# A change to a kernel

A Trainium2 kernel in Tile for eight cores. Each change is traced through the code before it is run; then its result is given, and at the end why.

## The inputs

From the reference program:

~~~python
kernel_name = 'mk_adaln_d1_jaxref_r8_e93e4c'
_drawn_inputs = setup_float32
def setup_float32(seed: int=0):
    np.random.seed(seed)
    _w = jnp.asarray
    def _L0_attn_setup():
        import jax, jax.numpy as jnp
        import numpy as np
        B, T, D = (4, 512, 128)
        EPS = 1e-06
        key = jax.random.key(0)
        ks = jax.random.split(key, 9)
        s = 0.02
        f32 = jnp.float32
        return {'x_seq': jax.random.normal(ks[0], (B, T, D), f32), 'W_q': jax.random.normal(ks[1], (D, D), f32) * s, 'b_q': jax.random.normal(ks[2], (D,), f32) * s, 'W_k': jax.random.normal(ks[3], (D, D), f32) * s, 'b_k': jax.random.normal(ks[4], (D,), f32) * s, 'W_v': jax.random.normal(ks[5], (D, D), f32) * s, 'b_v': jax.random.normal(ks[6], (D,), f32) * s, 'W_a': jax.random.normal(ks[7], (D, D), f32) * s, 'b_a': jax.random.normal(ks[8], (D,), f32) * s}
    _L0_attn_in = _L0_attn_setup()
    def _L0_ffn_setup():
        import jax, jax.numpy as jnp
        import numpy as np
        B, S, D, H, E, K = (4, 128, 128, 256, 8, 2)
        key = jax.random.key(0)
        ks = jax.random.split(key, 5)
        s = 0.02
        return {'x': jax.random.normal(ks[0], (B, S, D), jnp.float32), 'W1': jax.random.normal(ks[1], (E, H, D), jnp.float32) * s, 'b1': jnp.zeros((E, H), jnp.float32), 'W2': jax.random.normal(ks[2], (E, D, H), jnp.float32) * s, 'b2': jnp.zeros((E, D), jnp.float32), 'Wg': jax.random.normal(ks[3], (E, D), jnp.float32) * s, 'bg': jnp.zeros((E,), jnp.float32)}
    _L0_ffn_in = _L0_ffn_setup()
    _L0_c = _w((lambda *s: np.random.randn(*s).astype(np.float32) * 0.05)(16, 128))
    _L0_wmod = _w((lambda *s: np.random.randn(*s).astype(np.float32) * 0.05)(128, 6 * 128) * 128 ** (-0.5))
    _d = {'L0_attn_x_seq': _L0_attn_in['x_seq'], 'L0_attn_W_q': _L0_attn_in['W_q'], 'L0_attn_b_q': _L0_attn_in['b_q'], 'L0_attn_W_k': _L0_attn_in['W_k'], 'L0_attn_b_k': _L0_attn_in['b_k'], 'L0_attn_W_v': _L0_attn_in['W_v'], 'L0_attn_b_v': _L0_attn_in['b_v'], 'L0_attn_W_a': _L0_attn_in['W_a'], 'L0_attn_b_a': _L0_attn_in['b_a'], 'L0_ffn_W1': _L0_ffn_in['W1'], 'L0_ffn_b1': _L0_ffn_in['b1'], 'L0_ffn_W2': _L0_ffn_in['W2'], 'L0_ffn_b2': _L0_ffn_in['b2'], 'L0_ffn_Wg': _L0_ffn_in['Wg'], 'L0_ffn_bg': _L0_ffn_in['bg'], 'L0_c': _L0_c, 'L0_wmod': _L0_wmod}
    _x0 = _d['L0_attn_x_seq']
    _d['L0_attn_x_seq'] = jax.random.normal(jax.random.fold_in(jax.random.key(0), 1), (16, 256, 128), dtype=_x0.dtype)
    del _x0
    return _d
def setup_float32(seed=0):
    import zlib
    import numpy as np
    out = dict(_drawn_inputs(seed))
    spreads = {'L0_ffn_b1': (0.0, 0.8), 'L0_ffn_b2': (0.0, 0.456), 'L0_ffn_bg': (0.0, 0.717)}
    factors = {'L0_attn_W_q': 8.0,
     'L0_attn_b_q': 48.165,
     'L0_attn_W_k': 8.0,
     'L0_attn_b_k': 60.669,
     'L0_attn_W_v': 6.253,
     'L0_attn_b_v': 8.0,
     'L0_attn_W_a': 8.0,
     'L0_attn_b_a': 8.0,
     'L0_ffn_W1': 7.168,
     'L0_ffn_W2': 5.469,
     'L0_ffn_Wg': 3.318}
    for name, (base, spread) in spreads.items():
        noise = np.random.default_rng([zlib.crc32(name.encode()), seed]).standard_normal(out[name].shape)
        drawn = base * np.exp(spread * noise) if base else spread * noise
        out[name] = jnp.asarray(drawn.astype(out[name].dtype))
    for name, factor in factors.items():
        out[name] = (out[name] * factor).astype(out[name].dtype)
    return out
def setup_inputs():
    return {k: jnp.asarray(v).astype(jnp.bfloat16) for k, v in setup_float32(0).items()}
~~~

## The kernel

This version passes the check below.

~~~python
import concourse.bass as bass
import concourse.tile as tile
from concourse import mybir
from concourse.libnrt import ArmIdentity, get_dma_mask_from_physical
F32 = mybir.dt.float32
BF16 = mybir.dt.bfloat16
U32 = mybir.dt.uint32
ALU = mybir.AluOpType
ACT = mybir.ActivationFunctionType
CORES = ("core_a", "core_b", "hbm")
NARMS = 128
def input_shard_spec():
    return {
        "L0_attn_x_seq": (CORES, None, None),
        "L0_c": (CORES, None),
        "L0_ffn_W1": (CORES, None, None),
        "L0_ffn_W2": (CORES, None, None),
    }
def chip_ranks(arm):
    base = arm.logical - arm.logical % 8
    got = {}
    for k in range(NARMS):
        a = ArmIdentity(k, n=NARMS)
        if base <= a.logical < base + 8:
            got[a.logical - base] = a
    return got
def kernel(tc, ins, outs):
    nc = tc.nc
    E = mybir.EngineType
    with (
        tc.tile_pool(name="sb", bufs=1) as sb,
        tc.tile_pool(name="hp", bufs=4) as hp,
        tc.tile_pool(name="psm", bufs=4, space=bass.MemoryType.PSUM) as psm,
        tc.tile_pool(name="psw", bufs=2, space=bass.MemoryType.PSUM) as psw,
        tc.tile_pool(name="psa", bufs=1, space=bass.MemoryType.PSUM) as psa,
    ):
        with tc.manual_schedule(engines={E.PE, E.Activation, E.DVE, E.Pool}):
            emit(tc, nc, ins, outs[0], sb, hp, psm, psw, psa)
def emit(tc, nc, ins, out_d, sb, hp, psm, psw, psa):
    v, s, g, pe, sy = nc.vector, nc.scalar, nc.gpsimd, nc.tensor, nc.sync
    B = range(2)
    def pair(shape, dt, nm):
        return [sb.tile(shape, dt, name=f"{nm}{b}") for b in B]
    x = sb.tile([128, 2, 2, 128], BF16, name="x")
    cT = sb.tile([128, 2], BF16, name="cT")
    wmod = sb.tile([128, 768], BF16, name="wmod")
    wat = {n: sb.tile([128, 128], BF16, name="w" + n) for n in "akqv"}
    bat = {n: sb.tile([128, 1], BF16, name="b" + n) for n in "akqv"}
    w1 = sb.tile([128, 2, 128], BF16, name="w1")
    w2 = sb.tile([128, 256], BF16, name="w2")
    wg = sb.tile([128, 8], BF16, name="wg")
    b1 = sb.tile([128, 8, 2], BF16, name="b1")
    b2 = sb.tile([8, 128], BF16, name="b2")
    bgb = sb.tile([128, 8], BF16, name="bgb")
    sy.dma_start(out=x[:], in_=ins["L0_attn_x_seq"][:, :, :].rearrange("b (p j) d -> p b j d", j=2))
    sy.dma_start(out=cT[:], in_=ins["L0_c"][:, :].rearrange("b d -> d b"))
    sy.dma_start(out=wmod[:], in_=ins["L0_wmod"][:, :])
    for n in "akq":
        sy.dma_start(out=wat[n][:], in_=ins[f"L0_attn_W_{n}"][:, :])
    def bias(n):
        sy.dma_start(out=bat[n][:], in_=ins[f"L0_attn_b_{n}"][:].unsqueeze(1))
    bias("a")
    sy.dma_start(out=w1[:], in_=ins["L0_ffn_W1"][:, :, :].rearrange("e (p c) d -> p (e c) d", c=2))
    sy.dma_start(out=w2[:], in_=ins["L0_ffn_W2"][:, :, :].rearrange("e o h -> o (e h)"))
    bias("k")
    bias("q")
    sy.dma_start(out=wat["v"][:], in_=ins["L0_attn_W_v"][:, :])
    bias("v")
    sy.dma_start(out=wg[:], in_=ins["L0_ffn_Wg"][:, :].rearrange("e d -> d e"))
    sy.dma_start(out=bgb[:], in_=ins["L0_ffn_bg"][:].unsqueeze(0).to_broadcast([128, 8]))
    sy.dma_start(out=b1[:], in_=ins["L0_ffn_b1"][:, :].rearrange("e (p c) -> p e c", c=2))
    sy.dma_start(out=b2[:], in_=ins["L0_ffn_b2"][:, :])
    dz = sb.tile([128, 128], BF16, name="dz")
    v.memset(dz[:], 0.0)
    warm = sb.tile([1, 1], F32, name="warm")
    v.memset(warm[:], 1.0)
    s.activation(warm[:], warm[:], ACT.Sqrt)
    epst = sb.tile([128, 1], F32, name="epst")
    v.memset(epst[:], 1e-5)
    idb = sb.tile([128, 128], BF16, name="idb")
    g.memset(idb[:], 0.0)
    g.affine_select(out=idb[:], in_=idb[:], compare_op=ALU.not_equal, fill=1.0, base=0,
                    pattern=[[-1, 128]], channel_multiplier=1)
    einv = sb.tile([128, 2], F32, name="einv")
    v.memset(einv[:], 0.36787944117144233)
    mhalf = sb.tile([128, 2], F32, name="mhalf")
    v.memset(mhalf[:], -0.5)
    moda = sb.tile([128, 6, 2], F32, name="moda")
    v.memset(moda[:], 0.0)
    v.memset(moda[:, 1:5:3, :], 1.0)
    mask = sb.tile([128, 384], BF16, name="mask")
    v.memset(mask[:], 1.0)
    onesb = sb.tile([1, 128], BF16, name="onesb")
    v.memset(onesb[:], 1.0)
    ones128 = sb.tile([128, 128], F32, name="ones128")
    v.memset(ones128[:], 1.0)
    va = pair([128, 2, 129], BF16, "va")
    sc = pair([128, 512], BF16, "sc")
    every = pair([128, 8, 256], BF16, "every")
    wall = sb.tile([128, 8, 4, 128], BF16, name="wall")
    for b in B:
        v.memset(va[b][:, :, 128:129], 1.0)
        v.memset(sc[b][:, 0:128], 0.0)
    v.memset(every[0][:], 0.0)
    idf = sb.tile([128, 128], F32, name="idf")
    g.memset(idf[:], 0.0)
    g.affine_select(out=idf[:], in_=idf[:], compare_op=ALU.not_equal, fill=1.0, base=0,
                    pattern=[[-1, 128]], channel_multiplier=1)
    for o in (0, 128):
        g.affine_select(out=mask[:, o:o + 128], in_=mask[:, o:o + 128], compare_op=ALU.is_ge, fill=0.0,
                        base=0, pattern=[[1, 128]], channel_multiplier=-1)
    iot = sb.tile([128, 8], U32, name="iot")
    g.iota(iot[:], pattern=[[1, 8]], base=0, channel_multiplier=0)
    bank = psa.tile([128, 512], F32, name="bank", tag="a")
    def warm_pe(n):
        for _ in range(n):
            pe.matmul(bank[:, 256:384], lhsT=dz[:], rhs=dz[:], start=True, stop=True)
    def ln_tiles(nm):
        return (sb.tile([128, 2, 6], F32, name="st" + nm), sb.tile([128, 2, 2], F32, name="mv" + nm),
                sb.tile([128, 2], F32, name="rs" + nm))
    def bn(ln, src, j):
        v.bn_stats(ln[0][:, j, :], src[:, j, :])
    def aggr(ln):
        for j in B:
            v.bn_aggr(ln[1][:, j, :], ln[0][:, j, :])
    def rstd_pool(ln):
        v.tensor_scalar(ln[2][:], ln[1][:, :, 1], 1e-5, None, ALU.add)
        g.tensor_tensor(ln[2][:], ln[2][:], mhalf[:], ALU.pow)
    def ln_apply(dst, src, ln):
        for j in B:
            v.tensor_scalar(dst[:, j, :], src[:, j, :], ln[1][:, j, 0:1], ln[2][:, j:j + 1], ALU.subtract, ALU.mult)
    lnA = [ln_tiles(f"a{b}") for b in B]
    lnB = [ln_tiles(f"b{b}") for b in B]
    xn = pair([128, 2, 128], BF16, "xn")
    hT = pair([128, 256], BF16, "hT")
    A = pair([128, 256], F32, "A")
    kT = pair([128, 256], BF16, "kT")
    qT = pair([128, 256], BF16, "qT")
    G = pair([128, 256], F32, "G")
    wk = pair([128, 256], BF16, "wk")
    x2 = pair([128, 2, 128], F32, "x2")
    rd = pair([128, 2], F32, "rd")
    xm = pair([128, 2, 128], F32, "xm")
    h2b = pair([128, 256], BF16, "h2b")
    h2f = pair([128, 256], F32, "h2f")
    comb = pair([128, 2, 8], F32, "comb")
    combT = pair([8, 256], BF16, "combT")
    gbb = sb.tile([128, 2, 2, 128], F32, name="gbb")
    mod = sb.tile([128, 6, 2], F32, name="mod")
    wT = sb.tile([128, 3, 128], BF16, name="wT")
    wmine = sb.tile([128, 4, 128], BF16, name="wmine")
    wv = sb.tile([128, 256], BF16, name="wv")
    sg = sb.tile([128, 2], F32, name="sg")
    silu = sb.tile([128, 2], BF16, name="silu")
    ph, pa, pkq, psc, pn, ph2, pl = ([None, None] for _ in range(7))
    warm_pe(30)
    g.tensor_tensor(sg[:], einv[:], cT[:], ALU.pow)
    for j in B:
        bn(lnA[0], x[:, 0], j)
    aggr(lnA[0])
    s.activation(lnA[0][2][:], lnA[0][1][:, :, 1], ACT.Sqrt, bias=epst[:])
    s.activation(warm[:], warm[:], ACT.Sigmoid)
    v.tensor_scalar(sg[:], sg[:], 1.0, None, ALU.add)
    bn(lnA[1], x[:, 1], 0)
    v.reciprocal(sg[:], sg[:])
    v.reciprocal(lnA[0][2][:], lnA[0][2][:])
    v.tensor_tensor(silu[:], sg[:], cT[:], ALU.mult)
    pm = psa.tile([128, 6, 2], F32, name="pm", tag="s")
    for j in range(6):
        pe.matmul(pm[:, j, :], lhsT=wmod[:, j * 128:(j + 1) * 128], rhs=silu[:], start=True, stop=True)
    pw = psw.tile([128, 3, 128], BF16, name="pw", tag="w")
    for i, n in enumerate("akq"):
        pe.transpose(pw[:, i, :], wat[n][:], idb[:])
    s.activation(wT[:], pw[:], ACT.Copy)
    def lnT(b):
        ph[b] = psm.tile([128, 2, 128], BF16, name="ph", tag="m")
        for j in B:
            pe.transpose(ph[b][:, j, :], xn[b][:, j, :], idb[:])
    def hview(b):
        return hT[b][:].rearrange("d (p j) -> d j p", j=2)
    ln_apply(xn[0], x[:, 0], lnA[0])
    lnT(0)
    bn(lnA[1], x[:, 1], 1)
    v.tensor_tensor(mod[:], pm[:], moda[:], ALU.add)
    aggr(lnA[1])
    rstd_pool(lnA[1])
    v.tensor_scalar(hview(0), ph[0][:], mod[:, 1, 0:1], mod[:, 0, 0:1], ALU.mult, ALU.add)
    gate = sb.tile([128, 4, 2], F32, name="gate")
    sgn = sb.tile([128, 2, 2], F32, name="sgn")
    gm = sb.tile([128, 2, 2], F32, name="gm")
    dga = sb.tile([128, 2, 128], BF16, name="dga")
    dgb = sb.tile([128, 2, 2, 128], F32, name="dgb")
    gv = mod[:, 2::3, :]
    v.tensor_scalar(sgn[:], gv, 0.0, 2.0, ALU.is_ge, ALU.mult)
    v.scalar_tensor_tensor(gm[:], gv, -1.0, gv, ALU.mult, ALU.max)
    v.tensor_scalar(gm[:], gm[:], 0.25, None, ALU.max)
    v.scalar_tensor_tensor(gate[:, 0:2, :], sgn[:], -1.0, gm[:], ALU.add, ALU.mult)
    for b in B:
        v.tensor_scalar(dga[:, b, :], idb[:], gate[:, 0, b:b + 1], None, ALU.mult)
    bvb = sb.tile([128, 128], BF16, name="bvb")
    g.tensor_copy(bvb[:], bat["v"][:].to_broadcast([128, 128]))
    g.memset(every[1][:], 0.0)
    def proj_a(b):
        pa[b] = psm.tile([128, 256], F32, name="pa", tag="m")
        pe.matmul(pa[b][:], lhsT=wT[:, 0, :], rhs=hT[b][:], start=True, stop=True)
        s.activation(A[b][:], pa[b][:], ACT.Sigmoid, bias=bat["a"][:])
    def proj_kq(b):
        pkq[b] = psm.tile([128, 2, 256], F32, name="pkq", tag="m")
        for i in B:
            pe.matmul(pkq[b][:, i, :], lhsT=wT[:, 1 + i, :], rhs=hT[b][:], start=True, stop=True)
    def evac_k(b):
        s.activation(kT[b][:], pkq[b][:, 0, :], ACT.Relu, bias=bat["k"][:])
    def evac_q(b):
        s.activation(qT[b][:], pkq[b][:, 1, :], ACT.Relu, bias=bat["q"][:])
    def eps(b):
        v.tensor_scalar(A[b][:], A[b][:], 1e-6, None, ALU.add)
    def scan(b):
        rv = A[b][:, ::-1]
        v.tensor_tensor_scan(G[b][:, ::-1], rv, rv, 1.0, ALU.mult, ALU.bypass)
    def wkmul(b):
        v.tensor_tensor(wk[b][:], kT[b][:], G[b][:], ALU.mult)
    def scores(b):
        psc[b] = psm.tile([128, 384], F32, name="psc", tag="m")
        pe.matmul(psc[b][:, 0:128], lhsT=wk[b][:, 128:256], rhs=qT[b][:, 128:256], start=True, stop=True)
        pe.matmul(psc[b][:, 128:384], lhsT=wk[b][:, 0:128], rhs=qT[b][:], start=True, stop=True)
    def values(b):
        pv = psw.tile([128, 2, 128], F32, name="pv", tag="w")
        bs = slice(b * 128, (b + 1) * 128)
        for k in B:
            pe.matmul(pv[:, k, :], lhsT=hT[b][:, k * 128:(k + 1) * 128], rhs=wv[:, bs], start=True, stop=False)
            pe.matmul(pv[:, k, :], lhsT=bvb[:], rhs=dga[:, b, :], start=False, stop=True)
        s.activation(va[b][:, :, 0:128], pv[:], ACT.Copy)
    def masked(b):
        v.tensor_tensor(sc[b][:, 128:512], psc[b][:], mask[:], ALU.mult)
    def numer(b):
        pn[b] = psm.tile([128, 2, 129], F32, name="pn", tag="m")
        for j in B:
            pe.matmul(pn[b][:, j, :], lhsT=sc[b][:, 256 + j:512:2], rhs=va[b][:, 0, :], start=True, stop=False)
            pe.matmul(pn[b][:, j, :], lhsT=sc[b][:, j:256:2], rhs=va[b][:, 1, :], start=False, stop=True)
    def denom(b):
        v.tensor_scalar(rd[b][:], pn[b][:, :, 128], 1e-6, None, ALU.add)
        v.reciprocal(rd[b][:], rd[b][:])
    def resid(b, j):
        v.scalar_tensor_tensor(x2[b][:, j, :], pn[b][:, j, 0:128], rd[b][:, j:j + 1], x[:, b, j, :],
                               ALU.mult, ALU.add)
    def gate_rows():
        pgb = psa.tile([128, 4, 128], F32, name="pgb", tag="s")
        pe.matmul(pgb[:].rearrange("p i d -> p (i d)"), lhsT=ones128[:],
                  rhs=dgb[:].rearrange("p i b d -> p (i b d)"), start=True, stop=True)
        s.activation(gbb[:], pgb[:].rearrange("p (i b) d -> p i b d", i=2), ACT.Copy)
    def own_expert():
        pT = psw.tile([128, 4, 128], BF16, name="pT", tag="w")
        w2v = w2[:].rearrange("o (p c) -> o c p", c=2)
        for c in B:
            pe.transpose(pT[:, c, :], w1[:, c, :], idb[:])
            pe.transpose(pT[:, 2 + c, :], w2v[:, c, :], idb[:])
        v.tensor_copy(wmine[:], pT[:])
    def wv_fold():
        pwv = psw.tile([128, 256], F32, name="pwv", tag="w")
        pe.matmul(pwv[:], lhsT=wat["v"][:], rhs=dga[:].rearrange("p b d -> p (b d)"), start=True, stop=True)
        s.activation(wv[:], pwv[:], ACT.Copy)
    warm_pe(6)
    proj_a(0)
    proj_kq(0)
    evac_k(0)
    evac_q(0)
    wv_fold()
    ln_apply(xn[1], x[:, 1], lnA[1])
    warm_pe(6)
    lnT(1)
    s.activation(hview(1), ph[1][:], ACT.Identity, scale=mod[:, 1, 1:2], bias=mod[:, 0, 1:2])
    eps(0)
    scan(0)
    values(0)
    wkmul(0)
    own_expert()
    proj_a(1)
    proj_kq(1)
    scores(0)
    masked(0)
    warm_pe(6)
    v.reciprocal(gate[:, 2:4, :], gate[:, 0:2, :])
    with tc.collective(replica_groups=[list(range(8))], shared_outs=[wall[:]], sems=1) as cc:
        inc = cc.remote_dma_broadcast_einops(wall[:].rearrange("p e k d -> p e (k d)"),
                                             wmine[:].rearrange("p k d -> p (k d)"), remote_sem=cc.sems[0],
                                             repeat="R p f -> S p R f")
        g.tensor_scalar(A[1][:], A[1][:], 1e-6, None, ALU.add)
        for i in B:
            g.tensor_scalar(dgb[:, 1 - i, 0, :], idf[:], gate[:, 3 - 2 * i, 0:1], None, ALU.mult)
        numer(0)
        denom(0)
        evac_k(1)
        evac_q(1)
        resid(0, 0)
        resid(0, 1)
        bn(lnB[0], x2[0], 0)
        bn(lnB[0], x2[0], 1)
        aggr(lnB[0])
        rstd_pool(lnB[0])
        scan(1)
        wkmul(1)
        warm_pe(16)
        values(1)
        scores(1)
        warm_pe(8)
        for i in B:
            g.tensor_scalar(dgb[:, 1 - i, 1, :], idf[:], gate[:, 3 - 2 * i, 1:2], None, ALU.mult)
        cc.wait_inc(cc.sems[0], inc, acquire=[wall[:]])
    def ln2_tr(b):
        ph2[b] = psm.tile([128, 2, 128], F32, name="ph2", tag="m")
        for j in B:
            pe.transpose(ph2[b][:, j, :], xm[b][:, j, :], idf[:])
        h2v = ph2[b][:].rearrange("d j p -> d (j p)")
        if b == 0:
            s.activation(h2b[b][:], h2v, ACT.Identity, scale=mod[:, 4, b:b + 1], bias=mod[:, 3, b:b + 1])
            v.tensor_scalar(h2f[b][:], h2v, mod[:, 4, b:b + 1], mod[:, 3, b:b + 1], ALU.mult, ALU.add)
        else:
            s.activation(h2f[b][:], h2v, ACT.Identity, scale=mod[:, 4, b:b + 1], bias=mod[:, 3, b:b + 1])
            g.tensor_copy(h2b[b][:], h2f[b][:])
    wgT = sb.tile([128, 8], F32, name="wgT")
    b1f = sb.tile([128, 8, 2], F32, name="b1f")
    lg = pair([128, 2, 8], F32, "lg")
    mx = pair([128, 2, 8], F32, "mx")
    ix = pair([128, 2, 8], U32, "ix")
    dl = pair([128, 2, 2], F32, "dl")
    tw = pair([128, 2, 2], F32, "tw")
    eq = pair([128, 2, 2, 8], F32, "eq")
    def logits(b):
        pl[b] = psa.tile([128, 2, 8], F32, name="pl", tag="s")
        for j in (1, 0):
            pe.matmul(pl[b][:, j, :], lhsT=h2f[b][:, j * 128:(j + 1) * 128], rhs=wgT[:], start=True, stop=True)
    def top2(b):
        v.tensor_tensor(lg[b][:], pl[b][:], bgb[:].unsqueeze(1).to_broadcast([128, 2, 8]), ALU.add)
        for j in B:
            v.max(mx[b][:, j, :], lg[b][:, j, :])
        v.tensor_tensor(dl[b][:], mx[b][:, :, 0:2], mx[b][:, :, 0:2][:, :, ::-1], ALU.subtract)
        s.activation(tw[b][:], dl[b][:], ACT.Sigmoid)
        for j in B:
            v.max_index(ix[b][:, j, :], mx[b][:, j, :], lg[b][:, j, :])
        v.tensor_tensor(eq[b][:], iot[:].unsqueeze(1).unsqueeze(1).to_broadcast([128, 2, 2, 8]),
                        ix[b][:, :, 0:2].unsqueeze(3).to_broadcast([128, 2, 2, 8]), ALU.is_equal)
    def combine(b):
        v.tensor_tensor(eq[b][:], eq[b][:], tw[b][:].unsqueeze(3).to_broadcast([128, 2, 2, 8]), ALU.mult)
        v.tensor_tensor(comb[b][:], eq[b][:, :, 0, :], eq[b][:, :, 1, :], ALU.add)
    def combine_tr(b):
        pct = psa.tile([8, 256], F32, name="pct", tag="s")
        for j in B:
            pe.transpose(pct[:, j * 128:(j + 1) * 128], comb[b][:, j, :], idf[:])
        s.activation(combT[b][:], pct[:], ACT.Copy)
    mine = pair([128, 2, 128], BF16, "mine")
    x2g = pair([128, 2, 128], F32, "x2g")
    acc = [None, None]
    pz, he, py, pd = {}, {}, {}, {}
    ON_DVE = ((0, 1), (1, 1), (1, 3), (1, 5))
    def z(b, e):
        pz[b, e] = psm.tile([128, 2, 256], F32, name="pz", tag="m")
        for c in B:
            pe.matmul(pz[b, e][:, c, :], lhsT=wall[:, e, c, :], rhs=h2b[b][:], start=True, stop=True)
    def act(b, e):
        he[b, e] = hp.tile([128, 2, 256], BF16, name="he")
        for c in B:
            if (b, e) in ON_DVE:
                v.tensor_scalar(he[b, e][:, c, :], pz[b, e][:, c, :], b1f[:, e, c:c + 1], 0.0, ALU.add, ALU.max)
            else:
                s.activation(he[b, e][:, c, :], pz[b, e][:, c, :], ACT.Relu, bias=b1f[:, e, c:c + 1])
    def y(b, e):
        i = e % 2
        if i == 0:
            py[b, e // 2] = psw.tile([128, 2, 2, 128], F32, name="py", tag="w")
        for j in B:
            for c in B:
                pe.matmul(py[b, e // 2][:, i, j, :], lhsT=he[b, e][:, c, j * 128:(j + 1) * 128],
                          rhs=wall[:, e, 2 + c, :], start=(c == 0), stop=(c == 1))
    def scale(b, q):
        pd[b, q] = hp.tile([128, 2, 2, 128], BF16, name="pd")
        cv = comb[b][:, :, 2 * q:2 * q + 2].rearrange("p j e -> p e j")
        v.tensor_tensor(pd[b, q][:], py[b, q][:], cv.unsqueeze(3).to_broadcast([128, 2, 2, 128]), ALU.mult)
    def fold_x2(b):
        g.tensor_tensor(x2g[b][:], x2[b][:], gbb[:, 1, b:b + 1, :].to_broadcast([128, 2, 128]), ALU.mult)
    def acc_first(b):
        acc[b] = bank[:, 0:256].rearrange("p (j d) -> p j d", j=2)
        pe.matmul(acc[b].rearrange("p j d -> p (j d)"), lhsT=idf[:], rhs=x2g[b][:].rearrange("p j d -> p (j d)"),
                  start=True, stop=False)
        for j in B:
            pe.matmul(acc[b][:, j, :], lhsT=combT[b][:, j * 128:(j + 1) * 128], rhs=b2[:], start=False, stop=False)
    def acc_pd(b, q):
        for i in B:
            pe.matmul(acc[b].rearrange("p j d -> p (j d)"), lhsT=idb[:],
                      rhs=pd[b, q][:, i].rearrange("p j d -> p (j d)"), start=False, stop=(q == 3 and i == 1))
    def send(b):
        v.tensor_tensor(mine[b][:], acc[b], gbb[:, 0, b:b + 1, :].to_broadcast([128, 2, 128]), ALU.mult)
        with tc.collective(replica_groups=[list(range(8))], shared_outs=[every[b][:]], sems=1,
                           alternate_barrier_sems=True) as cc:
            recv = cc.sems[0]
            for arm in tc.SwitchCoreId([mybir.EngineType.Pool], n=NARMS):
                ranks = chip_ranks(arm)
                me = arm.logical % 8
                dst = ranks[0]
                if me == 0:
                    total = sum(bin(get_dma_mask_from_physical(ranks[r].pa.phys, dst.pa.phys)).count("1")
                                for r in range(1, 8))
                    cc.wait_entry_barrier(synchronizes=[every[b][:]])
                    cc.wait_inc(recv, total, acquire=[every[b][:]])
                else:
                    cc.remote_dma(every[b][:, me, :], mine[b][:].rearrange("p j d -> p (j d)"),
                                  remote_sem=recv, pid=dst.pa.pnc, routing_id=dst.pa.rid,
                                  dma_engine_mask=get_dma_mask_from_physical(arm.pa.phys, dst.pa.phys))
        ov = out_d[:, :, :].rearrange("(r b) (p j) d -> b p r (j d)", b=2, j=2)[b]
        sy.dma_start(out=ov[:, 1:8, :], in_=every[b][:, 1:8, :])
        sy.dma_start(out=ov[:, 0, :], in_=mine[b][:].rearrange("p j d -> p (j d)"))
    def ln_apply_pool(dst, src, ln):
        for j in B:
            g.tensor_scalar(dst[:, j, :], src[:, j, :], ln[1][:, j, 0:1], ln[2][:, j:j + 1], ALU.subtract, ALU.mult)
    ln_apply(xm[0], x2[0], lnB[0])
    ln2_tr(0)
    masked(1)
    for n in range(3):
        z(0, n)
    v.tensor_copy(b1f[:], b1[:])
    v.tensor_copy(wgT[:], wg[:])
    logits(0)
    act(0, 0)
    act(0, 1)
    numer(1)
    denom(1)
    top2(0)
    resid(1, 0)
    resid(1, 1)
    bn(lnB[1], x2[1], 0)
    combine(0)
    bn(lnB[1], x2[1], 1)
    aggr(lnB[1])
    rstd_pool(lnB[1])
    ln_apply_pool(xm[1], x2[1], lnB[1])
    act(0, 2)
    seq = [(b, e) for b in B for e in range(8)]
    for n, (b, e) in enumerate(seq):
        if n + 3 < 16:
            z(*seq[n + 3])
        y(b, e)
        if e % 2 == 1:
            scale(b, e // 2)
        if b == 0:
            if e == 0:
                gate_rows()
                combine_tr(0)
            if e == 2:
                fold_x2(0)
                ln2_tr(1)
                fold_x2(1)
            if e == 4:
                logits(1)
                top2(1)
                acc_first(0)
            if e == 5:
                combine(1)
                acc_pd(0, 0)
            if e == 6:
                combine_tr(1)
            if e == 7:
                acc_pd(0, 1)
        if n + 3 < 16:
            act(*seq[n + 3])
        if b == 1:
            if e == 0:
                acc_pd(0, 2)
            if e == 1:
                acc_pd(0, 3)
                send(0)
            if e == 3:
                acc_first(1)
                acc_pd(1, 0)
            if e == 5:
                acc_pd(1, 1)
    acc_pd(1, 2)
    acc_pd(1, 3)
    send(1)
~~~

## The check

Each version is built for the chip and then run in the instruction-level simulator with its race detector on. The run must end, and the outputs must be finite and agree with the reference within bounds. A version can fail by a data race, a semaphore race, a deadlock, NaN or inf, wrong values, a read of memory that it has not written, or a refusal by the build. The simulator fills memory that was never written with NaN and refuses most reads of bytes that still belong to an earlier tile. Tile gives a tile its slot at its first write; tiles of one tag take their slots in the order in which the code first writes them, while other ready work may be reordered; a deadlock over slots is found when the kernel is built.

## Change 1, to the kernel above

~~~diff
--- before.py
+++ after.py
@@ -103,14 +103,23 @@
         v.memset(sc[b][:, 0:128], 0.0)
     v.memset(every[0][:], 0.0)
     idf = sb.tile([128, 128], F32, name="idf")
-    g.memset(idf[:], 0.0)
-    g.affine_select(out=idf[:], in_=idf[:], compare_op=ALU.not_equal, fill=1.0, base=0,
-                    pattern=[[-1, 128]], channel_multiplier=1)
-    for o in (0, 128):
-        g.affine_select(out=mask[:, o:o + 128], in_=mask[:, o:o + 128], compare_op=ALU.is_ge, fill=0.0,
-                        base=0, pattern=[[1, 128]], channel_multiplier=-1)
     iot = sb.tile([128, 8], U32, name="iot")
-    g.iota(iot[:], pattern=[[1, 8]], base=0, channel_multiplier=0)
+    epsr = sb.tile([1, 2, 129], F32, name="epsr")
+    v.memset(epsr[:], 0.0)
+    v.memset(epsr[:, :, 128:129], 1e-6)
+    onesf = sb.tile([1, 128], F32, name="onesf")
+    v.memset(onesf[:], 1.0)
+    ebase = sb.tile([128, 2], F32, name="ebase")
+    v.memset(ebase[:], 2.718281828459045)
+    g.memset(every[1][:], 0.0)
+    def late_constants():
+        g.memset(idf[:], 0.0)
+        g.affine_select(out=idf[:], in_=idf[:], compare_op=ALU.not_equal, fill=1.0, base=0,
+                        pattern=[[-1, 128]], channel_multiplier=1)
+        for o in (0, 128):
+            g.affine_select(out=mask[:, o:o + 128], in_=mask[:, o:o + 128], compare_op=ALU.is_ge, fill=0.0,
+                            base=0, pattern=[[1, 128]], channel_multiplier=-1)
+        g.iota(iot[:], pattern=[[1, 8]], base=0, channel_multiplier=0)
     bank = psa.tile([128, 512], F32, name="bank", tag="a")
     def warm_pe(n):
         for _ in range(n):
@@ -129,6 +138,11 @@
     def ln_apply(dst, src, ln):
         for j in B:
             v.tensor_scalar(dst[:, j, :], src[:, j, :], ln[1][:, j, 0:1], ln[2][:, j:j + 1], ALU.subtract, ALU.mult)
+    def ln_apply_pool(dst, src, ln):
+        for j in B:
+            g.tensor_scalar(dst[:, j, :], src[:, j, :], ln[1][:, j, 0:1], ln[2][:, j:j + 1], ALU.subtract, ALU.mult)
+    def rstd_act(ln):
+        s.activation(ln[2][:], ln[1][:, :, 1], ACT.Sqrt, bias=epst[:])
     lnA = [ln_tiles(f"a{b}") for b in B]
     lnB = [ln_tiles(f"b{b}") for b in B]
     xn = pair([128, 2, 128], BF16, "xn")
@@ -155,6 +169,7 @@
     ph, pa, pkq, psc, pn, ph2, pl = ([None, None] for _ in range(7))
     warm_pe(30)
     g.tensor_tensor(sg[:], einv[:], cT[:], ALU.pow)
+    late_constants()
     for j in B:
         bn(lnA[0], x[:, 0], j)
     aggr(lnA[0])
@@ -197,9 +212,6 @@
     v.scalar_tensor_tensor(gate[:, 0:2, :], sgn[:], -1.0, gm[:], ALU.add, ALU.mult)
     for b in B:
         v.tensor_scalar(dga[:, b, :], idb[:], gate[:, 0, b:b + 1], None, ALU.mult)
-    bvb = sb.tile([128, 128], BF16, name="bvb")
-    g.tensor_copy(bvb[:], bat["v"][:].to_broadcast([128, 128]))
-    g.memset(every[1][:], 0.0)
     def proj_a(b):
         pa[b] = psm.tile([128, 256], F32, name="pa", tag="m")
         pe.matmul(pa[b][:], lhsT=wT[:, 0, :], rhs=hT[b][:], start=True, stop=True)
@@ -228,18 +240,20 @@
         bs = slice(b * 128, (b + 1) * 128)
         for k in B:
             pe.matmul(pv[:, k, :], lhsT=hT[b][:, k * 128:(k + 1) * 128], rhs=wv[:, bs], start=True, stop=False)
-            pe.matmul(pv[:, k, :], lhsT=bvb[:], rhs=dga[:, b, :], start=False, stop=True)
+            pe.matmul(pv[:, k, :], lhsT=bat["v"][:].to_broadcast([128, 128]), rhs=dga[:, b, :], start=False, stop=True)
         s.activation(va[b][:, :, 0:128], pv[:], ACT.Copy)
     def masked(b):
         v.tensor_tensor(sc[b][:, 128:512], psc[b][:], mask[:], ALU.mult)
+    def numer_eps(b):
+        pn[b] = psm.tile([128, 2, 129], F32, name="pn", tag="m")
+        pe.matmul(pn[b][:].rearrange("p j d -> p (j d)"), lhsT=onesf[:], rhs=epsr[:].rearrange("p j d -> p (j d)"),
+                  start=True, stop=False)
     def numer(b):
-        pn[b] = psm.tile([128, 2, 129], F32, name="pn", tag="m")
-        for j in B:
-            pe.matmul(pn[b][:, j, :], lhsT=sc[b][:, 256 + j:512:2], rhs=va[b][:, 0, :], start=True, stop=False)
-            pe.matmul(pn[b][:, j, :], lhsT=sc[b][:, j:256:2], rhs=va[b][:, 1, :], start=False, stop=True)
+        for j in B:
+            pe.matmul(pn[b][:, j, :], lhsT=sc[b][:, 256 + j:512:2], rhs=va[b][:, 0, :], start=False, stop=False)
+            pe.matmul(pn[b][:, j, :], lhsT=sc[b][:, j:256:2], rhs=va[b][:, 1, :], start=False, stop=(j == 1))
     def denom(b):
-        v.tensor_scalar(rd[b][:], pn[b][:, :, 128], 1e-6, None, ALU.add)
-        v.reciprocal(rd[b][:], rd[b][:])
+        v.reciprocal(rd[b][:], pn[b][:, :, 128])
     def resid(b, j):
         v.scalar_tensor_tensor(x2[b][:, j, :], pn[b][:, j, 0:128], rd[b][:, j:j + 1], x[:, b, j, :],
                                ALU.mult, ALU.add)
@@ -259,52 +273,52 @@
         pwv = psw.tile([128, 256], F32, name="pwv", tag="w")
         pe.matmul(pwv[:], lhsT=wat["v"][:], rhs=dga[:].rearrange("p b d -> p (b d)"), start=True, stop=True)
         s.activation(wv[:], pwv[:], ACT.Copy)
-    warm_pe(6)
+    warm_pe(5)
     proj_a(0)
     proj_kq(0)
     evac_k(0)
     evac_q(0)
     wv_fold()
-    ln_apply(xn[1], x[:, 1], lnA[1])
-    warm_pe(6)
+    ln_apply_pool(xn[1], x[:, 1], lnA[1])
+    eps(0)
+    scan(0)
+    warm_pe(4)
+    wkmul(0)
+    own_expert()
+    numer_eps(0)
+    values(0)
+    v.reciprocal(gate[:, 2:4, :], gate[:, 0:2, :])
     lnT(1)
     s.activation(hview(1), ph[1][:], ACT.Identity, scale=mod[:, 1, 1:2], bias=mod[:, 0, 1:2])
-    eps(0)
-    scan(0)
-    values(0)
-    wkmul(0)
-    own_expert()
+    scores(0)
+    masked(0)
     proj_a(1)
     proj_kq(1)
-    scores(0)
-    masked(0)
-    warm_pe(6)
-    v.reciprocal(gate[:, 2:4, :], gate[:, 0:2, :])
     with tc.collective(replica_groups=[list(range(8))], shared_outs=[wall[:]], sems=1) as cc:
         inc = cc.remote_dma_broadcast_einops(wall[:].rearrange("p e k d -> p e (k d)"),
                                              wmine[:].rearrange("p k d -> p (k d)"), remote_sem=cc.sems[0],
                                              repeat="R p f -> S p R f")
+        for i in B:
+            g.tensor_scalar(dgb[:, 1 - i, 0, :], idf[:], gate[:, 3 - 2 * i, 0:1], None, ALU.mult)
         g.tensor_scalar(A[1][:], A[1][:], 1e-6, None, ALU.add)
         for i in B:
-            g.tensor_scalar(dgb[:, 1 - i, 0, :], idf[:], gate[:, 3 - 2 * i, 0:1], None, ALU.mult)
+            g.tensor_scalar(dgb[:, 1 - i, 1, :], idf[:], gate[:, 3 - 2 * i, 1:2], None, ALU.mult)
         numer(0)
-        denom(0)
         evac_k(1)
         evac_q(1)
+        denom(0)
         resid(0, 0)
         resid(0, 1)
         bn(lnB[0], x2[0], 0)
         bn(lnB[0], x2[0], 1)
         aggr(lnB[0])
-        rstd_pool(lnB[0])
+        values(1)
+        s.activation(warm[:], warm[:], ACT.Sqrt)
+        rstd_act(lnB[0])
         scan(1)
-        wkmul(1)
-        warm_pe(16)
-        values(1)
-        scores(1)
-        warm_pe(8)
-        for i in B:
-            g.tensor_scalar(dgb[:, 1 - i, 1, :], idf[:], gate[:, 3 - 2 * i, 1:2], None, ALU.mult)
+        warm_pe(6)
+        gate_rows()
+        warm_pe(6)
         cc.wait_inc(cc.sems[0], inc, acquire=[wall[:]])
     def ln2_tr(b):
         ph2[b] = psm.tile([128, 2, 128], F32, name="ph2", tag="m")
@@ -322,24 +336,29 @@
     lg = pair([128, 2, 8], F32, "lg")
     mx = pair([128, 2, 8], F32, "mx")
     ix = pair([128, 2, 8], U32, "ix")
-    dl = pair([128, 2, 2], F32, "dl")
+    dl = pair([128, 2], F32, "dl")
+    ex = pair([128, 2], F32, "ex")
     tw = pair([128, 2, 2], F32, "tw")
     eq = pair([128, 2, 2, 8], F32, "eq")
     def logits(b):
         pl[b] = psa.tile([128, 2, 8], F32, name="pl", tag="s")
         for j in (1, 0):
             pe.matmul(pl[b][:, j, :], lhsT=h2f[b][:, j * 128:(j + 1) * 128], rhs=wgT[:], start=True, stop=True)
-    def top2(b):
+    def top2a(b):
         v.tensor_tensor(lg[b][:], pl[b][:], bgb[:].unsqueeze(1).to_broadcast([128, 2, 8]), ALU.add)
         for j in B:
             v.max(mx[b][:, j, :], lg[b][:, j, :])
-        v.tensor_tensor(dl[b][:], mx[b][:, :, 0:2], mx[b][:, :, 0:2][:, :, ::-1], ALU.subtract)
-        s.activation(tw[b][:], dl[b][:], ACT.Sigmoid)
+        v.tensor_tensor(dl[b][:], mx[b][:, :, 1], mx[b][:, :, 0], ALU.subtract)
+        g.tensor_tensor(ex[b][:], ebase[:], dl[b][:], ALU.pow)
         for j in B:
             v.max_index(ix[b][:, j, :], mx[b][:, j, :], lg[b][:, j, :])
+    def top2b(b):
         v.tensor_tensor(eq[b][:], iot[:].unsqueeze(1).unsqueeze(1).to_broadcast([128, 2, 2, 8]),
                         ix[b][:, :, 0:2].unsqueeze(3).to_broadcast([128, 2, 2, 8]), ALU.is_equal)
     def combine(b):
+        v.tensor_scalar(tw[b][:, :, 0], ex[b][:], 1.0, None, ALU.add)
+        v.reciprocal(tw[b][:, :, 0], tw[b][:, :, 0])
+        v.tensor_tensor(tw[b][:, :, 1], tw[b][:, :, 0], ex[b][:], ALU.mult)
         v.tensor_tensor(eq[b][:], eq[b][:], tw[b][:].unsqueeze(3).to_broadcast([128, 2, 2, 8]), ALU.mult)
         v.tensor_tensor(comb[b][:], eq[b][:, :, 0, :], eq[b][:, :, 1, :], ALU.add)
     def combine_tr(b):
@@ -351,7 +370,7 @@
     x2g = pair([128, 2, 128], F32, "x2g")
     acc = [None, None]
     pz, he, py, pd = {}, {}, {}, {}
-    ON_DVE = ((0, 1), (1, 1), (1, 3), (1, 5))
+    ON_DVE = ((1, 1), (1, 3), (1, 5))
     def z(b, e):
         pz[b, e] = psm.tile([128, 2, 256], F32, name="pz", tag="m")
         for c in B:
@@ -408,31 +427,34 @@
         ov = out_d[:, :, :].rearrange("(r b) (p j) d -> b p r (j d)", b=2, j=2)[b]
         sy.dma_start(out=ov[:, 1:8, :], in_=every[b][:, 1:8, :])
         sy.dma_start(out=ov[:, 0, :], in_=mine[b][:].rearrange("p j d -> p (j d)"))
-    def ln_apply_pool(dst, src, ln):
-        for j in B:
-            g.tensor_scalar(dst[:, j, :], src[:, j, :], ln[1][:, j, 0:1], ln[2][:, j:j + 1], ALU.subtract, ALU.mult)
+    g.tensor_copy(wgT[:], wg[:])
+    g.tensor_copy(b1f[:], b1[:])
+    v.reciprocal(lnB[0][2][:], lnB[0][2][:])
     ln_apply(xm[0], x2[0], lnB[0])
     ln2_tr(0)
+    wkmul(1)
+    scores(1)
     masked(1)
-    for n in range(3):
+    warm_pe(4)
+    numer_eps(1)
+    for n in range(2):
         z(0, n)
-    v.tensor_copy(b1f[:], b1[:])
-    v.tensor_copy(wgT[:], wg[:])
-    logits(0)
     act(0, 0)
     act(0, 1)
     numer(1)
+    logits(0)
+    z(0, 2)
     denom(1)
-    top2(0)
     resid(1, 0)
     resid(1, 1)
+    top2a(0)
     bn(lnB[1], x2[1], 0)
+    bn(lnB[1], x2[1], 1)
+    top2b(0)
+    aggr(lnB[1])
+    rstd_act(lnB[1])
+    act(0, 2)
     combine(0)
-    bn(lnB[1], x2[1], 1)
-    aggr(lnB[1])
-    rstd_pool(lnB[1])
-    ln_apply_pool(xm[1], x2[1], lnB[1])
-    act(0, 2)
     seq = [(b, e) for b in B for e in range(8)]
     for n, (b, e) in enumerate(seq):
         if n + 3 < 16:
@@ -441,24 +463,27 @@
         if e % 2 == 1:
             scale(b, e // 2)
         if b == 0:
-            if e == 0:
-                gate_rows()
-                combine_tr(0)
+            if e == 1:
+                fold_x2(0)
+                v.reciprocal(lnB[1][2][:], lnB[1][2][:])
+                ln_apply(xm[1], x2[1], lnB[1])
             if e == 2:
-                fold_x2(0)
                 ln2_tr(1)
                 fold_x2(1)
+            if e == 3:
+                combine_tr(0)
             if e == 4:
                 logits(1)
-                top2(1)
+                top2a(1)
                 acc_first(0)
             if e == 5:
-                combine(1)
+                top2b(1)
                 acc_pd(0, 0)
             if e == 6:
+                combine(1)
+                acc_pd(0, 1)
+            if e == 7:
                 combine_tr(1)
-            if e == 7:
-                acc_pd(0, 1)
         if n + 3 < 16:
             act(*seq[n + 3])
         if b == 1:
~~~

### Trace

1. The hunks in order.
 - Constants: `idf`, `mask` and `iot` fills move into `late_constants()`. New tiles are `epsr` [1,2,129], `onesf` [1,128] and `ebase` [128,2]. `every[1]` memset moves up.
 - `ln_apply_pool` moves up; `rstd_act` (Sqrt, bias `epst`) is new.
 - `late_constants()` is called after the Pool pow that writes `sg`.
 - `bvb` goes; `values` uses `bat["v"][:].to_broadcast([128, 128])` as lhsT.
 - `numer_eps` opens the `pn` bank (tag "m") with a K=1 matmul; `numer` accumulates; `denom` is one reciprocal.
 - Order before and inside the collective changes; `gate_rows` moves inside it.
 - `top2` splits into `top2a`/`top2b`; the sigmoid becomes pow plus reciprocal.
 - `ON_DVE` loses (0,1). The tail order changes.

2. Late constants. Readers of `idf`: `dgb` on Pool, inside the collective, later on the same queue; `ln2_tr`, `combine_tr` and `acc_first`, later still. `mask` is filled with 1.0 by `v.memset(mask[:], 1.0)` at the top and read in `masked(0)`. `iot` is read in `top2b`. Each write is emitted before its first read, so Tile sees the dependency. `every[1]` is memset before `send(1)`. Closed.

3. `epsr` under an fp32 matmul: `onesf` [1,128] and `epsr` [1,258], K=1, M=128, N=258. Output `pn` is 258 fp32 = 1032 bytes, inside one 2 KiB bank. Both operands start at partition 0 and are fp32. Rows 0..127 are zero and column 128 of each j is 1e-6. `v.memset(epsr[:], 0.0)` comes first, then the slice. Closed.

4. Accumulation in `pn`: does the group survive? `numer_eps` has start=True over all 258 columns, so bits of the bank clear and those columns' bits set. `numer` then uses start=False for j=0 and j=1, each adding to the set columns. The Trainium skill's PSUM page says a matmul without `first_mm` adds where the bit is set. No other start=True lands in that bank until the tile is released. The final stop is only on (j==1, second); stop on columns of j=0 comes never by itself. The page says `last_mm` has no observable effect on hardware. Could a simulator group check object to a read of j=0? The passing `acc` does a similar thing: `acc_first` opens with one full-width matmul, adds per-j pieces with stop=False, and closes full-width. Here the matmul with the stop writes only j=1's columns. The printed lines show no check that tracks stop per column; the read follows the last matmul.

5. Denominator: before, pn[:, :, 128] + 1e-6; now the same sum inside PSUM. Reciprocal reads PSUM [128,2] stride 129, one PSUM input. Values equal up to rounding.

6. The `bat["v"]` lhsT: [128,1] broadcast to [128,128], step 0 in the free dimension, bf16. Value: lhsT[k,m] = b_v[k], the same as `bvb` held. Is a zero step legal for a stationary operand? The skill's FWL row gives the column step range from -1,023 to 1,024 elements, which contains 0. The operand's partitions come from dim 0, unchanged. Closed.

7. Tag "m" has 4 slots; trace first writes in order. ph0, pa0, pkq0, pn0 (`numer_eps(0)`), ph1, psc0, pa1, pkq1. Does a slot wait close a cycle?
 - ph1 takes ph0's slot, released by hview(0) on DVE, early.
 - psc0 takes pa0's slot, released by the sigmoid A[0].
 - pa1 takes pkq0's, released by evac_k(0), evac_q(0) on Act, both before.
 - pkq1 needs a fourth: live are pn0, ph1, psc0, pa1. It takes ph1's, whose release is the Act Identity emitted just after lnT(1). proj_a(1) itself needs hT1, so that Identity is already complete.
 The pn0 tile lives long, until resid(0,1).

8. Next: ph2_0 follows. Live: pn0, psc0, pa1, pkq1. psc0 released by masked(0), pa1 by the sigmoid, pkq1 by evac_q(1), pn0 by resid(0,1). ph2_0 takes the psc0 slot. psc1 (`scores(1)`) then pa1's. pn1 (`numer_eps(1)`) takes pkq1's or pn0's. pz00 takes the other. pz01 needs ph2_0 freed by Act h2b and DVE h2f, both emitted in `ln2_tr(0)`, before `wkmul(1)` on DVE. pz02 comes after numer(1) and logits(0) on PE: it takes psc1's slot, freed by masked(1). The PE does not stall ahead of something masked(1) needs: scores(1) precedes. Then loop n=0: z(0,3) needs pz00 freed by act(0,0), emitted earlier. z(0,4) at n=1 needs pz01 or pn1, freed by act(0,1) and resid(1,1), both earlier. n=2: z(0,5), then `ln2_tr(1)`; live pz02, pz03, pz04 and so on.

9. Count at n=2. Allocations in order: pz02, pz03(n=0), pz04(n=1), pz05(n=2), ph2_1. Four slots hold pn1/pz00/pz01/pz02 before n=0. pz03, pz04, pz05 take those of pn1, pz00, pz01. ph2_1 takes pz02's, freed by act(0,2), emitted before the loop. At n=3 pz06 takes pz03's, freed by act(0,3) at the end of n=0. Act order: act(0,3), act(0,4), then ln2_tr(1)'s Act, then act(0,5). No Act instruction waits on a later PE one.

10. Tag "w" with 2 slots: pw, pwv, pT, pv0, pv1, py. pT takes pw's, freed by the wT copy. pv0 takes pwv's, freed by the wv copy on Act. pv1 takes pT's, freed by the DVE copy. py00 takes pv0's, then py01 pv1's. Closed.

11. Tag "s" with 1 slot: pm, pgb, pl0, pct0, pl1, pct1. pm is freed by `mod` on DVE. pgb inside the collective is read by s.activation(gbb), emitted at once. pl0 follows, freed by top2a(0)'s lg on DVE. pct0 at e==3 is freed by Act combT; pl1 at e==4; pct1 at e==7 after top2a(1). `gate_rows` reads all four `dgb` quarters: (0,0),(1,0),(0,1),(1,1) written by Pool earlier in the collective. Good.

12. Collective ordering on Pool: A[1] eps and `dgb` before the wait; `scan(1)` uses A[1]. Does anything on Pool before `cc.wait_inc` await something after it? No: `gate[:, 2:4]` is DVE, emitted before; the broadcast waits on `wmine` from DVE.

13. Engine queues around Act. In the collective: evac_k(1), evac_q(1), values(1)'s va copy, the warm Sqrt, rstd_act(lnB0), gbb. The Sqrt waits on aggr (DVE), which waits on numer(0). No loop.

14. Softmax pair. Before: tw = sigmoid(mx0-mx1), sigmoid(mx1-mx0). Now dl = mx1-mx0 ≤ 0, ex = e^dl, tw0 = 1/(1+ex), tw1 = tw0·ex. Same. pow with base 2.718 on Pool, [128,2] fp32 inputs in SBUF. `einv` uses the same form. dl bounded, no overflow.

15. `comb` and `pct`: combine(0) before the loop; scale(0,0) at e=1 reads it. combine(1) at b=0,e=6; scale(1,0) later. eq and ix: top2b(1) at e==5 precedes combine(1). combT0 at e==3 precedes acc_first(0) at e==4; combT1 at e==7 precedes acc_first(1). `x2g[0]` at e==1 after gbb. Closed.

16. `warm_pe` writes bank columns 256:384 with start=True, which clears that bank's bits. The last `warm_pe(4)` precedes acc_first. lnB0 rstd: Sqrt then reciprocal in the tail, before `ln_apply`; lnB1: rstd_act then reciprocal at e==1, then xm1 before ln2_tr(1) at e==2. Good.

17. Weighing: nothing found is certain. The riskiest new access is the `pn` group opened by K=1 over both j; the start=False lines close it. Smaller residue is the zero-step weight and the partial stop. The forecast is a pass.

Verdict before the run: it passes the check (chance of passing: 77 in 100).

### Result

The version passed the check.

## Why change 1 passed

A near version read memory that it had not written, or went out of bounds:

~~~text
concourse.bass_interp.WorkerFailure: Worker process crashed during simulation: 1 (exit code 1), 3 (exit code 1), 4 (exit code 1), 5 (exit code 1), 6 (exit code 1), 8 (exit code 1)
Worker 1 raised RuntimeError: Attempt to read data for sbuf tensor b1f_426 (id: 98) accessed memory that's uninitialized
(The other workers' errors are in this exception's `raised`, and on stderr.)
~~~

From that version to this one:

~~~diff
--- before.py
+++ after.py
@@ -428,4 +428,6 @@
         sy.dma_start(out=ov[:, 1:8, :], in_=every[b][:, 1:8, :])
         sy.dma_start(out=ov[:, 0, :], in_=mine[b][:].rearrange("p j d -> p (j d)"))
+    g.tensor_copy(wgT[:], wg[:])
+    g.tensor_copy(b1f[:], b1[:])
     v.reciprocal(lnB[0][2][:], lnB[0][2][:])
     ln_apply(xm[0], x2[0], lnB[0])
@@ -440,6 +442,4 @@
     act(0, 0)
     act(0, 1)
-    v.tensor_copy(wgT[:], wg[:])
-    v.tensor_copy(b1f[:], b1[:])
     numer(1)
     logits(0)
~~~

The place that could most easily have broken is the bias tile `b1f`. `act(0, 0)` and `act(0, 1)` run in the tail before the loop and pass `bias=b1f[:, e, c:c + 1]` to `s.activation`, and with (0, 1) gone from `ON_DVE` both read it on ScalarE. The only write of `b1f` is its copy from `b1`. This version emits `g.tensor_copy(wgT[:], wg[:])` and `g.tensor_copy(b1f[:], b1[:])` at the head of the tail, so each read finds an earlier write and Tile adds the wait from Pool to ScalarE.

In the near version `v.tensor_copy(b1f[:], b1[:])` stood after `act(0, 1)`. When the two reads were traced no write existed, so no dependency could hold them back. The message names exactly `b1f` as uninitialized. `wgT`, copied before `logits(0)` in both versions, is not named. The rule comes from the code's emission order and the message: a read is tied only to writes emitted before it. The copies are legal on Pool, since all four tiles are in SBUF. The kernel before the change also copied `b1f` ahead of `act(0, 0)`.

The trace in hindsight. The pass was forecast without reaching this risk: no step traces `b1f` or `wgT`, and step 1 covers their move only with "The tail order changes". Step 17 weighed the `pn` group as the main risk instead. The slot walk of steps 7 to 11 recounts correctly in its allocation order.

Step 3 is false in "Rows 0..127 are zero": `epsr` is [1, 2, 129], one row, and the zeros are entries 0 to 127 of each j.

Step 6 took a zero step as legal from a fast-weight-load range, which is a condition for that mode and no general legality rule; step 4 left the partial stop to unprinted checks. The run settles both for the build and simulator; chip behaviour was not run.

To carry over. When a change moves a copy that fills a tile, check that it is still emitted before every read of that tile, including reads inside helper calls such as `act`, because a read emitted earlier gets no wait on it.
